# State-space layer, local attention and routed expert feed-forward over eight sequences

A Trainium2 kernel in raw Bass, and a series of changes to it. Each change is traced through the code, then its result is given.

The kernel carries eight sequences of 512 tokens through a state-space layer, windowed attention and sixteen passes of an eight-expert gated feed-forward. The feed-forward is the main loop of 32 chunks a pass: the tensor engine fills `pg` and `pu`, the scalar engine takes the tanh and copies the up product, the vector and Pool engines form the gated product in `h_b`, and the tensor engine accumulates it into `pd`. Each engine's `interleave` places generators such as `Ssm`, `Att` and `Head` in and between chunks by slot numbers measured in chunks. Slots fix only the program order on one engine; counted semaphores order the engines against each other. The side work shares PSUM through `Banks`, whose `take`, `fill` and `free` pass the single `side_ps` bank and the two `att_ps` banks from turn to turn.

## The inputs

The reference program's inputs, by name, type and shape:

~~~text
L0_attn_a_x: float32 [8, 512, 128]
L0_attn_a_W_in: float32 [128, 128]
L0_attn_a_Kx: float32 [64, 1, 3]
L0_attn_a_Kz: float32 [64, 1, 3]
L0_attn_a_W_xproj: float32 [24, 64]
L0_attn_a_W_dt: float32 [64, 8]
L0_attn_a_b_dt: float32 [64]
L0_attn_a_A_log: float32 [64, 8]
L0_attn_a_D: float32 [64]
L0_attn_a_W_out: float32 [128, 128]
L0_attn_b_Wq: float32 [128, 128]
L0_attn_b_bq: float32 [128]
L0_attn_b_Wk: float32 [128, 128]
L0_attn_b_bk: float32 [128]
L0_attn_b_Wv: float32 [128, 128]
L0_attn_b_bv: float32 [128]
L0_attn_b_Wo: float32 [128, 128]
L0_attn_b_bo: float32 [128]
L0_ffn_w_router: float32 [128, 8]
L0_ffn_w_gating: float32 [128, 8]
L0_ffn_w_gate: float32 [8, 128, 512]
L0_ffn_w_up: float32 [8, 128, 512]
L0_ffn_w_down: float32 [8, 512, 128]
~~~

## The kernel

This version passes the check below. Parts that the changes do not touch are left out, as marked.

~~~python
import contextlib
import numpy as np
import concourse.bass as bass
from concourse import mybir
from concourse.alu_op_type import AluOpType as ALU
F32 = mybir.dt.float32
F32R = mybir.dt.float32r
ACT = mybir.ActivationFunctionType
AX = mybir.AxisListType.X
B, L, D = 8, 512, 128
P = 128
TT = L // P
INNER, DSTATE, DTRANK = 64, 8, 8
KT = INNER * DSTATE // P
HEADS, HD = 16, 8
CHUNK, LEFT = 10, 25
QT = 100
NQT = -(-L // QT)
KW = QT + LEFT + 1
E, F = 8, 512
NCH = E * F // P
CPE = F // P
LAG = 4
EPS = 1e-5
NEG = -1e30
ORDER = [(0, 1), (1, 1), (2, 1)] + [p for b in range(3, B) for p in ((b - 3, 2), (b, 1))] + [(b, 2) for b in (5, 6, 7)]
MAIN_OF = {p: m for m, p in enumerate(ORDER)}
NM = len(ORDER)
NC = NCH * NM
SETUP = 40
NXB = 4
NH, NU_R = 8, 3
T_HEAD = [-9, 25] + [NCH * m - 8 for m in range(2, NM)]
T_END = [NCH * (m + 1) + LAG + 1.5 for m in range(NM)]
def _ssm_slots(i):
    if i == 0:
        return dict(ln=-33, win=-31, dt=-26, k=(-24, -21.5, -19, -16.5), y=-10.5)
    if i == 1:
        return dict(ln=1.5, win=3.5, dt=6, k=(9, 12, 15, 18), y=23.5)
    if i == 2:
        return dict(ln=30, win=32.5, dt=36, k=(40, 43, 46, 49), y=54.5)
    o = NCH * (2 * i - 4)
    return dict(ln=o - 8, win=o - 5, dt=o + 1, k=(o + 7, o + 13, o + 26, o + 32), y=o + 42)
T_SSM = [_ssm_slots(i) for i in range(B)]
T_ATT = [38 + 55 * b for b in range(B)]
ATT_PACE = [2.6] + [3.0] * (B - 2) + [2.5]
_COLS = {}
def _layout():
    at = 0
    for name, n in (("w_bc", 16), ("w_dtx", 128), ("w_dt", 128), ("w_q", 128), ("w_k", 128), ("w_v", 128),
                    ("w_in", 128), ("k_conv", 3),
                    ("b_dt", 1), ("a_log", KT), ("d_skip", 1), ("w_out_y", 128), ("w_out_z", 128),
                    ("w_route", 2 * E), ("b_q", 1), ("b_k", 1),
                    ("b_v", 1), ("w_o", 128), ("b_o", 128), ("ident", 128),
                    ("mask", KW), ("lo_ssm", 1), ("bc_sign", 1)):
        _COLS[name] = (at, n)
        at += n
    return at
NPACK = _layout()
NRAW = _COLS["w_in"][0]
def build(nc, x_d, pack_d, wg_d, wu_d, wd_d, out_d):
    ctx = contextlib.ExitStack()
    with ctx:
        def sb(name, shape, dt=F32):
            return ctx.enter_context(nc.sbuf_tensor(name, shape, dt))
        def sem(name):
            s = ctx.enter_context(nc.semaphore(name))
            sems.append(s)
            return s
        sems = []
        pack = sb("pack", [P, NPACK - NRAW])
        def pk(name):
            at, n = _COLS[name]
            return pack[:, at - NRAW:at - NRAW + n] if at >= NRAW else raw[:, at:at + n]
        wg = [sb(f"w_gate_{v}", [P, NCH, P], F32R) for v in ("hi", "lo")]
        wu = [sb(f"w_up_{v}", [P, NCH, P], F32R) for v in ("hi", "lo")]
        wd = sb("w_down", [P, NCH, P])
        wq = [sb(f"w_q_{v}", [P, P], F32R) for v in ("hi", "lo")]
        wk = [sb(f"w_k_{v}", [P, P], F32R) for v in ("hi", "lo")]
        wv = [sb(f"w_v_{v}", [P, P], F32R) for v in ("hi", "lo")]
        wbc = [sb(f"w_bc_{v}", [P, 2 * DSTATE], F32R) for v in ("hi", "lo")]
        wdt = [sb(f"w_dt_{v}", [P, P], F32R) for v in ("hi", "lo")]
        neg_a = sb("neg_a", [P, KT])
        half = sb("half", [P, TT])
        xb = [sb(f"x{i}", [P, TT, D]) for i in range(NXB)]
        xn_ffn = sb("ffn_rows", [P, TT, D])
        fx = [sb(f"ffn_x{s}", [P, L]) for s in range(2)]
        fxh = [sb(f"ffn_x_hi{s}", [P, L], F32R) for s in range(2)]
        fxl = [sb(f"ffn_x_lo{s}", [P, L], F32R) for s in range(2)]
        h_b = sb("h", [P, NH, L])
        u_b = sb("u", [P, NU_R, L])
        ln_buf = {k: (sb(f"bn6_{k}", [P, TT, 6]), sb(f"mv_{k}", [P, TT, 2]), sb(f"rstd_{k}", [P, TT]))
                  for k in ("ssm_ln", "att_ln", "ffn_ln")}
        lg = sb("route", [P, TT, 2, E])
        lmax = sb("route_max", [P, TT, 2])
        mix = [sb(f"mix{s}", [P, TT, E]) for s in range(2)]
        cws = sb("mix_sums", [P, TT, 4])
        arena = sb("arena", [P, 10, L])
        xb2, zb, delta, tot, cv, sxT = (arena[:, i, :] for i in range(6))
        btile, ctile = ([arena[:, i + s, :] for s in range(2)] for i in (6, 8))
        bc_t = sb("bc_rows", [2 * DSTATE, L])
        bc_d = [nc.dram_tensor(f"bc_spread{s}", (2 * DSTATE, L), F32, kind="Internal").ap() for s in range(2)]
        x_raw = arena[:, 3, :].rearrange("p (t d) -> p t d", t=TT)
        dec = arena[:, 4:6, :]
        xn_ssm = arena[:, 0, :].rearrange("p (t d) -> p t d", t=TT)
        raw = u_b[:, 1:3, :].rearrange("p a b -> p (a b)")[:, 0:NRAW]
        xs = sb("xs_lo", [P, L], F32R)[:, :]
        xsm = arena[:, 2, :].bitcast(F32R)
        NU = 8 * KW
        N_V, N_S = NQT * HEADS * 40, max(2 * NU, 4 * L)
        with contextlib.ExitStack() as shared:
            qk_s = shared.enter_context(nc.sbuf_tensor("qk_parts", [P, 2, 2, L], F32R))
        att_ar = sb("att_arena", [P, N_S + N_V + L + 2 * QT + 8])
        sel = att_ar[0:2 * DSTATE, 0:2 * DSTATE * INNER]
        s_u = [att_ar[:, i * NU:(i + 1) * NU].rearrange("p (r g k) -> p r g k", r=2, g=4) for i in range(2)]
        o1 = N_S
        v_t = att_ar[:, o1:o1 + N_V].rearrange("p (t h e) -> p t h e", t=NQT, e=40)
        v_w = att_ar[:, o1:o1 + N_V].rearrange("p (t g x) -> p t g x", t=NQT, g=4)
# ... lines 119 to 128 left out
        XW = L + 2
        with contextlib.ExitStack() as shared:
            ax = shared.enter_context(nc.sbuf_tensor("attn_x", [P, 2, XW], F32R))
# ... lines 132 to 136 left out
        pg = [ctx.enter_context(nc.psum_tensor(f"pg{i}", [P, L], F32)) for i in range(2)]
        pu = [ctx.enter_context(nc.psum_tensor(f"pu{i}", [P, L], F32)) for i in range(2)]
        pd = ctx.enter_context(nc.psum_tensor("pd", [P, L], F32))
        att_ps = [ctx.enter_context(nc.psum_tensor(f"att_ps{i}", [P, L], F32)) for i in range(2)]
        side_ps = [ctx.enter_context(nc.psum_tensor("side_ps", [P, L], F32))]
        packed, raw_loaded, stored = sem("packed"), sem("raw_loaded"), sem("stored")
        res_loaded = [sem(f"res_loaded{i}") for i in range(NXB)]
        w_loaded, wd_loaded = [sem(f"w_loaded{i}") for i in range(NH)], sem("wd_loaded")
        w_hi, w_lo, w_small, w_prep, wdt_full = sem("w_hi"), [sem("w_lo0"), sem("w_lo1")], sem("w_small"), sem("w_prep"), sem("wdt_full")
        pads_set, bias_full = sem("pads_set"), sem("bias_full")
        raw_packed, sel_set, bc_full = sem("raw_packed"), sem("sel_set"), sem("bc_full")
        g_full, u_full, gate_done, h_done = sem("g_full"), sem("u_full"), sem("gate_done"), sem("h_done")
        gated, u_done = sem("gated"), sem("u_done")
        down_done, summed = sem("down_done"), sem("summed")
        att_full, att_free = ([sem(f"att_{v}{i}") for i in range(2)] for v in ("full", "free"))
# ... lines 152 to 164 left out
            def __init__(self, eng, s):
                self.eng, self.s, self.n = eng, s, 0
            def count(self, ins):
                self.n += 1
                ins.then_inc(self.s, 1)
            def wait(self):
                self.eng.wait_ge(self.s, self.n)
            def __call__(self, ins):
                self.count(ins)
                self.wait()
        class Banks:
            def __init__(self, ps, full, free):
                self.banks, self.full, self.freed, self.n = ps, full, free, {}
            def at(self, name):
                u, n = self.n[name], len(self.banks)
                return u % n, u // n + 1
            def take(self, pe, name):
                u = self.n[name] = len(self.n)
                i, turn = self.at(name)
                if turn > 1:
                    pe.wait_ge(self.freed[i], turn - 1)
                return self.banks[i]
            def ps(self, name):
                return self.banks[self.at(name)[0]]
            def fill(self, ins, name):
                ins.then_inc(self.full[self.at(name)[0]], 1)
            def wait(self, eng, name):
                i, turn = self.at(name)
                eng.wait_ge(self.full[i], turn)
            def free(self, ins, name):
                ins.then_inc(self.freed[self.at(name)[0]], 1)
            def wait_free(self, eng, name):
                i, turn = self.at(name)
                eng.wait_ge(self.freed[i], turn)
        ab = Banks(att_ps, att_full, att_free)
        b = Banks(side_ps, side_full, side_free)
        def split3(out, w, x_parts, first=True, last=True):
            nc.tensor.matmul(out, w[0], x_parts[0], start=first, stop=False)
            nc.tensor.matmul(out, w[0], x_parts[1], start=False, stop=False)
            return nc.tensor.matmul(out, w[1], x_parts[0], start=False, stop=last)
        def tok(rows_d, i):
            return rows_d[i].rearrange("(t p) d -> p t d", p=P)
        def rows(x):
            return x[:, :, :].rearrange("p t d -> p (t d)")
        ident = pk("ident")
        def norm_dve(dve, link, kind, k, x, xn):
# ... lines 211 to 222 left out
        def norm_pool(pool, link, kind, k):
            stats, rstd_done, _ = ln_sems[kind]
            _, mv, rstd = ln_buf[kind]
            pool.wait_ge(stats, TT * (k + 1))
            link(nc.gpsimd.tensor_scalar(rstd[:, :], mv[:, :, 1], EPS, None, ALU.add))
            nc.gpsimd.tensor_tensor(rstd[:, :], rstd[:, :], half[:, :], ALU.pow).then_inc(rstd_done, 1)
        def norm_pe(pe, b, kind, k, name, xn):
            ps = b.take(pe, name)
            pe.wait_ge(ln_sems[kind][2], TT * (k + 1))
            for t in range(TT):
                last = nc.tensor.transpose(ps[:, t * P:(t + 1) * P], xn[:, t, :], ident)
            b.fill(last, name)
        class Head:
            @staticmethod
            def pe(pe, link, m):
                t0, slot = T_HEAD[m], m % 2
                yield t0 + 2.5
                norm_pe(pe, b, "ffn_ln", m, ("ln2", m), xn_ffn)
                yield t0 + 4.5
                name = ("route", m)
                ps = b.take(pe, name)
                pe.wait_ge(fx_f32, m + 1)
                for t in range(TT):
                    last = nc.tensor.matmul(ps[:, t * 2 * E:(t + 1) * 2 * E], fx[slot][:, t * P:(t + 1) * P],
                                            pk("w_route"), start=True, stop=True)
                b.fill(last, name)
            @staticmethod
            def act(act, link, m):
                t0, slot = T_HEAD[m], m % 2
                yield t0 + 3
                b.wait(act, ("ln2", m))
                ps = b.ps(("ln2", m))
                nc.scalar.copy(fx[slot][:, :], ps[:, :]).then_inc(fx_f32, 1)
                nc.scalar.copy(fxh[slot][:, :], ps[:, :]).then_inc(fx_hi, 1)
                yield t0 + 6
                b.wait_free(act, ("route", m))
                nc.scalar.activation(lg[:, :, 0, :], lg[:, :, 0, :], ACT.Exp).then_inc(route_exp, 1)
                nc.scalar.activation(lg[:, :, 1, :], lg[:, :, 1, :], ACT.Exp, scale=10.0).then_inc(route_exp, 1)
            @staticmethod
            def dve(dve, link, m):
                t0, slot = T_HEAD[m], m % 2
                cw = mix[slot]
                yield t0
# ... lines 266 to 290 left out
            def pool(pool, link, m):
                yield T_HEAD[m]
                norm_pool(pool, link, "ffn_ln", m)
        class Ssm:
            @staticmethod
            def pe(pe, link, i):
                at = T_SSM[i]
                yield at["ln"]
                norm_pe(pe, b, "ssm_ln", i, ("ln1", i), xn_ssm)
                yield at["win"]
                ps = b.take(pe, ("win", i))
                b.wait_free(pe, ("ln1", i))
                b.fill(nc.tensor.matmul(ps[:, :], pk("w_in"), sxT, start=True, stop=True), ("win", i))
                yield at["dt"]
                if i == 0:
                    pe.wait_ge(w_small, 1)
                pe.wait_ge(xs_done, i + 1)
                ps = b.take(pe, ("dt", i))
                for v in range(2):
                    last = nc.tensor.matmul(ps[:, :], wdt[v][:, :], xs, start=v == 0, stop=v == 1)
                b.fill(last, ("dt", i))
                ps = b.take(pe, ("bc", i))
                for v in range(2):
                    last = nc.tensor.matmul(ps[0:2 * DSTATE, :], wbc[v][:, :], xs, start=v == 0, stop=v == 1)
                b.fill(last, ("bc", i))
                if i == 0:
                    for k in range(KT):
                        yield at["k"][k] - 0.5
                        if k == 0:
                            b.wait_free(pe, ("bc", 0))
                            pe.wait_ge(sel_set, 1)
                        for row, bank, moved in ((2 * k, pg[k % 2], b_moved), (DSTATE + 2 * k, pu[k % 2], c_moved)):
                            if k >= 2:
                                pe.wait_ge(moved[k % 2], 16 * (k // 2))
# ... lines 325 to 337 left out
            def act(act, link, i):
                at = T_SSM[i]
                yield at["ln"] + 0.5
                b.wait(act, ("ln1", i))
                b.free(nc.scalar.copy(sxT, b.ps(("ln1", i))[:, :]), ("ln1", i))
                yield at["win"] + 2
                b.wait_free(act, ("win", i))
                nc.scalar.activation(xb2[0:INNER, :], cv[0:INNER, :], ACT.Silu).then_inc(silu_x, 1)
                nc.scalar.activation(xb2[INNER:P, :], cv[0:INNER, :], ACT.Silu).then_inc(silu_x, 1)
                nc.scalar.activation(zb[0:INNER, :], cv[INNER:P, :], ACT.Silu).then_inc(silu_x, 1)
                act.wait_ge(silu_x, 3 * i + 2)
                nc.scalar.activation(xsm, xb2, ACT.Copy, scale=pk("lo_ssm")).then_inc(xs_m, 1)
                yield at["dt"] + 0.5
                b.wait_free(act, ("dt", i))
                link.count(nc.scalar.activation(delta, delta, ACT.Exp))
                b.wait(act, ("bc", i))
                b.free(nc.scalar.activation(bc_t[:, :], b.ps(("bc", i))[0:2 * DSTATE, :], ACT.Tanh,
                                            scale=pk("bc_sign")[0:2 * DSTATE, :]), ("bc", i))
                link.wait()
                nc.scalar.activation(delta, delta, ACT.Ln, bias=1.0).then_inc(dt_soft, 1)
                for k in range(KT):
# ... lines 359 to 361 left out
                    if k >= 2:
                        act.wait_ge(y_part, KT * i + k - 1)
                    nc.scalar.activation(dec[:, k % 2, :], delta, ACT.Exp, scale=neg_a[:, k:k + 1]).then_inc(dec_exp, 1)
                    if i == 0:
                        act.wait_ge(bc_full, 2 * k + 1)
                        if k >= 2:
                            act.wait_ge(scan_done, k - 1)
                        nc.scalar.copy(btile[k % 2], pg[k % 2][:, :]).then_inc(b_moved[k % 2], 16)
                        act.wait_ge(bc_full, 2 * k + 2)
                        if k >= 2:
                            act.wait_ge(y_done, k - 1)
                        nc.scalar.copy(ctile[k % 2], pu[k % 2][:, :]).then_inc(c_moved[k % 2], 16)
            @staticmethod
            def dve(dve, link, i):
                at = T_SSM[i]
                x = rows(xb[i % NXB])
                yield at["ln"] - 2
                dve.wait_ge(raw_loaded, 16 * (i + 1))
                for _ in norm_dve(dve, link, "ssm_ln", i, x_raw, xn_ssm):
                    yield at["ln"] - 0.5
                yield at["win"] + 1
                b.wait(dve, ("win", i))
                ps, kc = b.ps(("win", i)), pk("k_conv")
                link(nc.vector.tensor_scalar(cv, ps[:, :], kc[:, 1:2], None, ALU.mult))
                link(nc.vector.scalar_tensor_tensor(cv[:, 1:L], ps[:, 0:L - 1], kc[:, 0:1], cv[:, 1:L], ALU.mult, ALU.add))
                b.free(nc.vector.scalar_tensor_tensor(cv[:, 0:L - 1], ps[:, 1:L], kc[:, 2:3], cv[:, 0:L - 1],
                                                      ALU.mult, ALU.add), ("win", i))
                yield at["win"] + 3
                dve.wait_ge(xs_m, i + 1)
                nc.vector.tensor_tensor(xs, xb2, xsm.bitcast(F32), ALU.subtract).then_inc(xs_done, 1)
                yield at["dt"] + 0.5
                b.wait(dve, ("dt", i))
                b.free(nc.vector.tensor_scalar(delta, b.ps(("dt", i))[:, :], pk("b_dt"), 20.0, ALU.add, ALU.min),
                       ("dt", i))
                yield at["dt"] + 1.5
                dve.wait_ge(dt_soft, i + 1)
                nc.vector.tensor_scalar(delta, delta, 1e-4, 1.0, ALU.max, ALU.min).then_inc(delta_done, 1)
                def scan(k):
                    d, bt = dec[:, k % 2, :], btile[k % 2]
                    dve.wait_ge(dec_exp, KT * i + k + 1)
                    link(nc.vector.tensor_scalar(d, d, 1e-4, 1.0, ALU.max, ALU.min))
                    dve.wait_ge(bx_done, KT * i + k + 1)
                    link(nc.vector.scalar_tensor_tensor(bt, d, 1.0, bt, ALU.subtract, ALU.mult))
                    nc.vector.tensor_tensor_scan(d, d, bt, 0.0, ALU.mult, ALU.add).then_inc(scan_done, 1)
                def total(k):
                    dve.wait_ge(y_part, KT * i + k + 1)
                    if k == 0:
                        ins = nc.vector.scalar_tensor_tensor(tot, xb2, pk("d_skip"), ctile[0], ALU.mult, ALU.add)
                    else:
                        dve.wait_ge(y_done, KT * i + k)
                        ins = nc.vector.tensor_tensor(tot, tot, ctile[k % 2], ALU.add)
                    ins.then_inc(y_done, 1)
# ... lines 414 to 430 left out
            def sp(sp, link, i):
                at = T_SSM[i]
                bc_r = bc_d[i % 2]
                yield at["dt"] + 1
                b.wait_free(sp, ("bc", i))
                sp.dma_start(bc_r, bc_t[:, :]).then_inc(bc_out, 16)
# ... lines 437 to 449 left out
            def pool(pool, link, i):
                at = T_SSM[i]
                yield at["ln"] - 2
                norm_pool(pool, link, "ssm_ln", i)
                def with_b(k):
                    pool.wait_ge(b_moved[k % 2], 16 * ((KT * i + k) // 2 + 1))
                    nc.gpsimd.tensor_tensor(btile[k % 2], btile[k % 2], xb2, ALU.mult).then_inc(bx_done, 1)
                def with_c(k):
                    pool.wait_ge(c_moved[k % 2], 16 * ((KT * i + k) // 2 + 1))
                    pool.wait_ge(scan_done, KT * i + k + 1)
                    nc.gpsimd.tensor_tensor(ctile[k % 2], ctile[k % 2], dec[:, k % 2, :], ALU.mult).then_inc(y_part, 1)
# ... lines 461 to 471 left out
        UNITS = [(i, p) for i in range(NQT) for p in range(2)]
        NUNIT = len(UNITS)
        def size(i):
            nq = min(QT, L - i * QT)
            left = LEFT if i else 0
            return nq, nq + left, i * QT - left, LEFT - left
        class Att:
            @staticmethod
            def at(j, n):
                return T_ATT[j] + 13.5 + n * ATT_PACE[j]
            @staticmethod
            def end(j):
                return Att.at(j, NUNIT + 1)
            @staticmethod
            def pe(pe, link, j):
# ... lines 487 to 507 left out
                def scores(n):
                    i, p = UNITS[n]
                    nq, nk, k0, _ = size(i)
                    nke = nk + nk % 2
                    for rr in range(2):
                        r, name = 2 * p + rr, ("s", j, n, rr)
                        ps = ab.take(pe, name)
                        for g in range(4):
                            last = nc.tensor.matmul(ps[0:nq, g * KW:g * KW + nke],
                                                    q3[32 * r:32 * r + 32, g, i * QT:i * QT + nq],
                                                    k3[32 * r:32 * r + 32, g, k0:k0 + nke], start=True, stop=True)
                        ab.fill(last, name)
# ... lines 520 to 561 left out
            def act(act, link, j):
                at, t0 = (lambda n: Att.at(j, n)), T_ATT[j]
                yield t0 + 4.5
                ab.wait(act, ("ln3", j))
                nc.scalar.copy(axh[:, 0:L], ab.ps(("ln3", j))[:, :]).then_inc(x_hi, 1)
                yield t0 + 6.5
                for w, v in enumerate("qk"):
# ... lines 569 to 571 left out
                for n in range(NUNIT):
# ... lines 573 to 576 left out
                    u = s_u[n % 2][0:nq, :, :, 0:nk]
                    nc.scalar.activation(u, u, ACT.Exp, scale=float(HD) ** -0.5).then_inc(s_exp, 1)
                    yield at(n + 5 / 3)
                    if n >= 1:
                        ab.wait(act, ("o", j, n - 1))
                    for rr in range(2):
                        name = ("t", j, n, rr)
                        ab.wait(act, name)
                        ps = ab.ps(name)[0:nk, 0:4 * QT].rearrange("p (g q) -> p g q", g=4)[:, :, 0:nq]
                        ab.free(nc.scalar.copy(pt_r[rr][0:nk, :, 0:nq], ps), name)
            @staticmethod
            def dve(dve, link, j):
# ... lines 589 to 629 left out
                def maxima(n):
                    nq, nk, _, _ = size(UNITS[n][0])
                    ab.wait_free(dve, ("s", j, n, 0))
                    ab.wait_free(dve, ("s", j, n, 1))
                    if n >= 1:
                        dve.wait_ge(s_sub, NUNIT * j + n)
                    nc.vector.reduce_max(smax[0:nq, :, :], s_u[n % 2][0:nq, :, :, 0:nk], AX).then_inc(s_max, 1)
                def normalised(n):
                    i, p = UNITS[n]
                    nq = size(i)[0]
                    name = ("o", j, n)
                    ab.wait(dve, name)
                    ps, to = ab.ps(name), attT[:, i * QT:i * QT + nq]
                    link(nc.vector.reciprocal(rinv[:, 0:nq], ps[:, P:P + nq]))
                    ab.free(nc.vector.tensor_tensor((to, att_part[:, 0:nq])[p], ps[:, 0:nq], rinv[:, 0:nq], ALU.mult), name)
                    if p == 1:
                        ab.wait_free(dve, ("o", j, n - 1))
                        ab.wait_free(dve, name)
                        nc.vector.tensor_tensor(to, to, att_part[:, 0:nq], ALU.add).then_inc(att_done, 1)
# ... lines 649 to 663 left out
            def sp(sp, link, j):
                for w, (v, dst, parts) in enumerate((("q", q3, (0, 0, 1, 1)), ("k", k3, (0, 1, 0, 1)))):
                    for g in range(4):
                        yield T_ATT[j] + 7 + 2 * w + 0.5 * g
                        if g == 0:
                            ab.wait_free(sp, (v, j))
                        for i, part in enumerate(parts):
                            sp.dma_start(dst[i::4, g, 0:L].bitcast(F32),
                                         qk_s[32 * g:32 * g + 32, w, part, :].bitcast(F32)).then_inc(qk_moved, 16)
# ... lines 673 to 694 left out
        def load_x(sp, link, i):
            if i:
                yield T_SSM[i]["ln"] - 3
                b.wait(sp, ("y", i - 1))
                sp.dma_start(x_raw[:, :, :], tok(x_d, i)).then_inc(raw_loaded, 16)
            else:
                yield -SETUP
            if i < NXB:
                sp.dma_start(xb[i][:, :, :], tok(x_d, i)).then_inc(res_loaded[i], 16)
        def store(sp, link, i):
            yield T_END[MAIN_OF[i, 2]]
            sp.wait_ge(summed, E * TT * (MAIN_OF[i, 2] + 1))
            sp.dma_start(tok(out_d, i), xb[i % NXB][:, :, :]).then_inc(stored, 16)
            if i + NXB < B:
                yield T_END[MAIN_OF[i, 2]] + 1.5
                sp.wait_ge(stored, 16 * (i + 1))
                sp.dma_start(xb[i % NXB][:, :, :], tok(x_d, i + NXB)).then_inc(res_loaded[i % NXB], 16)
        def w_part(j, v):
            return (wg, wu)[j // E][v][:, CPE * (j % E):CPE * (j % E + 1), :].rearrange("p a b -> p (a b)")
        def interleave(jobs, eng, link, step):
            streams = []
# ... lines 716 to 718 left out
            def run(c):
                while streams:
                    first = min(streams, key=lambda s: s[0])
                    if first[0] > c:
                        return
                    slot = next(first[1], None)
                    if slot is None:
                        streams.remove(first)
                    else:
                        first[0] = max(first[0], slot)
            for c in range(-SETUP, NC + LAG + 3):
                for _ in step(c) or ():
                    run(c)
                run(c + 0.5)
            run(10 ** 6)
        def downs(c):
            d = c - LAG
            return [x for x in ((d - 1, d), (d,), (d,), ())[(d - 1) % CPE] if 0 <= x < NC]
        with nc.Block() as block:
            @block.tensor
            def _(pe):
                def chunk(c):
                    if c < 0:
                        return
                    if c == 0:
                        pe.wait_ge(w_lo[0], E)
                        pe.wait_ge(w_lo[1], E)
                        pe.wait_ge(wd_loaded, 16 * E)
                        pe.wait_ge(pads_set, 10)
                    if c < NC:
                        m = c // NCH
                        if c % NCH == 0:
                            pe.wait_ge(fx_hi, m + 1)
                            b.wait_free(pe, ("ln2", m))
                        if c >= 2:
                            pe.wait_ge(gated, c - 1)
                        split3(pg[c % 2][:, :], [w[:, c % NCH, :] for w in wg],
                               (fxh[m % 2][:, :], fxl[m % 2][:, :])).then_inc(g_full, 1)
                    d = c - 1
                    if 0 <= d < NC:
                        m = d // NCH
                        if d >= 2:
                            pe.wait_ge(u_done, d - 1)
                        split3(pu[d % 2][:, :], [w[:, d % NCH, :] for w in wu],
                               (fxh[m % 2][:, :], fxl[m % 2][:, :])).then_inc(u_full, 1)
                    yield
                    for d in downs(c):
                        pe.wait_ge(h_done, d + 1)
                        if d % CPE == 0 and d:
                            pe.wait_ge(summed, TT * (d // CPE))
                        for t in range(TT):
                            last = nc.tensor.matmul(pd[:, t * P:(t + 1) * P], h_b[:, d % NH, t * P:(t + 1) * P],
                                                    wd[:, d % NCH, :], start=d % CPE == 0 and t == 0,
                                                    stop=d % CPE == CPE - 1 and t == TT - 1)
                        last.then_inc(down_done, 1)
                pe.wait_ge(packed, 16)
                pe.wait_ge(raw_packed, 16)
                nc.tensor.matmul(pg[0][:, 0:P], pk("w_dtx")[0:DTRANK, :], pk("w_dt")[0:DTRANK, :],
                                 start=True, stop=True).then_inc(wdt_full, 1)
                nc.tensor.matmul(pg[1][:, 0:P], pk("b_v").broadcast_to([P, P]), pk("w_o"),
                                 start=True, stop=True).then_inc(bias_full, 1)
                interleave([(Ssm.pe, i) for i in range(B)] + [(Att.pe, j) for j in range(B)] + [(Head.pe, m) for m in range(NM)], pe, None, chunk)
            @block.sync
            def _(sp):
                sp.dma_start(x_raw[:, :, :], tok(x_d, 0)).then_inc(raw_loaded, 16)
                sp.dma_start(pack[:, :], pack_d[:, NRAW:NPACK]).then_inc(packed, 16)
                sp.dma_start(raw, pack_d[:, 0:NRAW]).then_inc(raw_packed, 16)
                def chunk(c):
                    j = c + SETUP - 1
                    if 0 <= j < 2 * E:
                        if j >= NH:
                            sp.wait_ge(w_lo[j % 2], (j - NH) // 2 + 1)
                        sp.dma_start(h_b[:, j % NH, :], (wg_d, wu_d)[j // E][j % E]).then_inc(w_loaded[j % NH], 16)
                    e = c + SETUP - 1 - 2 * E
                    if 0 <= e < E:
                        sp.dma_start(wd[:, CPE * e:CPE * (e + 1), :],
                                     wd_d[e].rearrange("(c p) h -> p c h", p=P)).then_inc(wd_loaded, 16)
                interleave([(load_x, i) for i in range(B)] + [(store, i) for i in range(B)] + [(Ssm.sp, i) for i in range(1, B)]
                           + [(Att.sp, j) for j in range(B)], sp, None, chunk)
                sp.wait_ge(stored, 16 * B)
            @block.scalar
            def _(act):
                link = Chain(act, act_step)
                def split_w(j):
                    act.wait_ge(w_loaded[j % NH], 16 * (j // NH + 1))
                    nc.scalar.copy(w_part(j, 0), h_b[:, j % NH, :]).then_inc(w_hi, 1)
                def chunk(c):
                    if c < 0:
                        if 0 <= c + SETUP - 8 < 2 * E:
                            split_w(c + SETUP - 8)
                        return
                    if c < NC:
                        act.wait_ge(g_full, c + 1)
                        if c == 0:
                            act.wait_ge(w_lo[0], E)
                            act.wait_ge(w_lo[1], E)
                            act.wait_ge(w_small, 2)
                        if c >= NH:
                            act.wait_ge(down_done, c - NH + 1)
                        nc.scalar.activation(h_b[:, c % NH, :], pg[c % 2][:, :], ACT.Tanh,
                                             scale=0.5).then_inc(gate_done, 1)
                    d = c - 1
                    if 0 <= d < NC:
                        act.wait_ge(u_full, d + 1)
                        if d >= NU_R:
                            act.wait_ge(h_done, d - NU_R + 1)
                        nc.scalar.copy(u_b[:, d % NU_R, :], pu[d % 2][:, :]).then_inc(u_done, 1)
                    yield
                def small_weights(act, link, k):
                    yield -SETUP
                    act.wait_ge(w_prep, 1)
                    link(nc.scalar.activation(neg_a[:, :], neg_a[:, :], ACT.Exp, scale=-1.0))
                    nc.scalar.activation(neg_a[:, :], neg_a[:, :], ACT.Ln, bias=1.0).then_inc(w_prep, 1)
                interleave([(small_weights, 0)] + [(Ssm.act, i) for i in range(B)] + [(Att.act, j) for j in range(B)]
                           + [(Head.act, m) for m in range(NM)], act, link, chunk)
            @block.vector
            def _(dve):
                link = Chain(dve, dve_step)
                def weigh(e):
                    m = e // E
                    x = xb[ORDER[m][0] % NXB]
                    if e % E == 0:
                        dve.wait_ge(mix_ready, m + 1)
                    dve.wait_ge(down_done, CPE * (e + 1))
                    for t in range(TT):
                        if e:
                            dve.wait_ge(summed, TT * (e - 1) + t + 1)
                        nc.vector.scalar_tensor_tensor(x[:, t, :], pd[:, t * P:(t + 1) * P],
                                                       mix[m % 2][:, t, e % E:e % E + 1], x[:, t, :],
                                                       ALU.mult, ALU.add).then_inc(summed, 1)
                def split_w(j):
                    dve.wait_ge(w_hi, j + 1)
                    nc.vector.tensor_tensor(w_part(j, 1), h_b[:, j % NH, :], w_part(j, 0).bitcast(F32),
                                            ALU.subtract).then_inc(w_lo[1], 1)
                def chunk(c):
                    if c < 0:
                        j = c + SETUP - 8
                        if 0 <= j < 2 * E and j % 2:
                            split_w(j)
                        return
                    d = c - 1
                    if 0 <= d < NC:
                        h = h_b[:, d % NH, :]
                        dve.wait_ge(gate_done, d + 1)
                        nc.vector.scalar_tensor_tensor(h, h, 1.0, pg[d % 2][:, :], ALU.add,
                                                       ALU.mult).then_inc(gated, 1)
                    d = c - 1 - LAG
                    if d >= 0 and d % CPE == CPE - 1:
                        weigh(d // CPE)
                    yield
                def small_weights(dve, link, k):
                    def both(dst, src):
                        link(nc.vector.tensor_copy(dst[0], src))
                        link(nc.vector.tensor_tensor(dst[1], src, dst[0].bitcast(F32), ALU.subtract))
                    mv = ln_buf["att_ln"][1]
                    yield T_SSM[0]["ln"] - 1.5
                    dve.wait_ge(packed, 16)
                    link(nc.vector.tensor_scalar(mv[:, 0:TT, 0], pk("a_log"), -1.0, None, ALU.mult))
                    nc.vector.tensor_tensor(neg_a[:, :], mv[:, 0:TT, 0], pk("a_log"), ALU.max).then_inc(w_prep, 1)
                    nc.vector.tensor_copy(sel.rearrange("p (n i) -> p n i", i=INNER),
                                          ident[0:2 * DSTATE, 0:2 * DSTATE].unsqueeze(2)
                                          .broadcast_to([2 * DSTATE, 2 * DSTATE, INNER])).then_inc(sel_set, 1)
                    yield T_SSM[0]["ln"] + 0.5
                    dve.wait_ge(raw_packed, 16)
                    both([w[:, :] for w in wbc], pk("w_bc"))
                    dve.wait_ge(wdt_full, 1)
                    link(nc.vector.tensor_copy(u_b[:, 0, 0:P], pg[0][:, 0:P]))
                    both([w[:, :] for w in wdt], u_b[:, 0, 0:P])
                    dve.wait_ge(bias_full, 1)
                    link(nc.vector.tensor_tensor(pk("b_o"), pg[1][:, 0:P], pk("b_o"), ALU.add))
                    dve.wait_ge(w_prep, 2)
                    link(nc.vector.scalar_tensor_tensor(neg_a[:, :], pk("a_log"), 0.0, neg_a[:, :], ALU.max, ALU.add))
                    nc.vector.tensor_scalar(neg_a[:, :], neg_a[:, :], -1.0, -1e-4, ALU.mult, ALU.add).then_inc(w_small, 1)
                    dve.wait_ge(w_small, 1)
                    yield T_SSM[0]["y"]
                    both([w[:, :] for w in wq], pk("w_q"))
                    both([w[:, :] for w in wk], pk("w_k"))
                    link(nc.vector.tensor_copy(wv[0][:, :], pk("w_v")))
                    nc.vector.tensor_tensor(wv[1][:, :], pk("w_v"), wv[0][:, :].bitcast(F32), ALU.subtract).then_inc(w_small, 1)
                interleave([(small_weights, 0)] + [(Ssm.dve, i) for i in range(B)]
                           + [(Att.dve, j) for j in range(B)] + [(Head.dve, m) for m in range(NM)], dve, link, chunk)
            @block.gpsimd
            def _(pool):
                link = Chain(pool, pool_step)
                def split_w(j):
                    pool.wait_ge(w_hi, j + 1)
                    nc.gpsimd.tensor_tensor(w_part(j, 1), h_b[:, j % NH, :], w_part(j, 0).bitcast(F32),
                                            ALU.subtract).then_inc(w_lo[0], 1)
                def chunk(c):
                    if c < 0:
                        j = c + SETUP - 8
                        if 0 <= j < 2 * E and j % 2 == 0:
                            split_w(j)
                        return
                    d = c - 2
                    if 0 <= d < NC:
                        h = h_b[:, d % NH, :]
                        pool.wait_ge(gated, d + 1)
                        pool.wait_ge(u_done, d + 1)
                        nc.gpsimd.tensor_tensor(h, h, u_b[:, d % NU_R, :], ALU.mult).then_inc(h_done, 1)
                    yield
                nc.gpsimd.memset(half[:, :], -0.5).then_inc(pads_set, 1)
# ... lines 921 to 928 left out
                interleave([(Ssm.pool, i) for i in range(B)] + [(Att.pool, j) for j in range(B)]
                           + [(Head.pool, m) for m in range(NM)], pool, link, chunk)
        nc.all_engine_barrier()
        nums = sorted(s.num for s in sems)
        nc.gpsimd.sem_clear(range(nums[0], nums[-1] + 1))
        nc.all_engine_barrier()
def _pack(w):
    out = np.zeros((P, NPACK), np.float32)
    def put(name, a):
        at, n = _COLS[name]
        a = np.asarray(a)
        out[:a.shape[0], at:at + a.shape[1]] = a
# ... lines 941 to 968 left out
    put("bc_sign", np.repeat([1.0, -1.0], DSTATE)[:, None])
    return out
def kernel(**inputs):
    import concourse.bacc as bacc
    from concourse.bass_utils import run_bass_kernel_spmd as run
    w = {k: np.asarray(v) for k, v in inputs.items()}
    arrays = {"x": w["L0_attn_a_x"], "pack": _pack(w), "w_gate": w["L0_ffn_w_gate"],
              "w_up": w["L0_ffn_w_up"], "w_down": w["L0_ffn_w_down"]}
    nc = bacc.Bacc("TRN2", target_bir_lowering=False, num_devices=1, dynamic_dma_scratch_size=256)
    aps = [nc.dram_tensor("in_" + n, a.shape, F32, kind="ExternalInput").ap() for n, a in arrays.items()]
    out = nc.dram_tensor("out", (B, L, D), F32, kind="ExternalOutput").ap()
    build(nc, *aps, out)
    r = run(nc, [{"in_" + n: np.ascontiguousarray(a) for n, a in arrays.items()}], core_ids=[0])
    return r.results[0]["out"]
~~~

## The check

Each version is built for the chip and then run in the instruction-level simulator with its race detector on. The run must end, and the outputs must be finite and agree with the reference within bounds. A version can fail by a data race (a PSUM bank conflict among them), a semaphore race, a deadlock, NaN or inf, wrong values, a read of memory that it has not written, or a refusal by the build. The simulator fills memory that was never written with NaN and refuses most reads of bytes that still belong to an earlier tile.

## Change 1, to the kernel above

~~~diff
--- before.py
+++ after.py
@@ -36,7 +36,7 @@
     if i == 0:
         return dict(ln=-33, win=-31, dt=-26, k=(-24, -21.5, -19, -16.5), y=-10.5)
     if i == 1:
-        return dict(ln=1.5, win=3.5, dt=6, k=(9, 12, 15, 18), y=23.5)
+        return dict(ln=0, win=2.5, dt=5.5, k=(9, 12, 15, 18), y=23.5)
     if i == 2:
         return dict(ln=30, win=32.5, dt=36, k=(40, 43, 46, 49), y=54.5)
     o = NCH * (2 * i - 4)
~~~

The change moves the second sequence's `ln`, `win` and `dt` slots earlier by 1.5, 1 and 0.5 chunks and leaves its `k` and `y` slots alone. Two things are to be checked: whether `x_raw` and `xn_ssm` are refilled only after their last readers for the first sequence, and whether every engine meets the turns of the single `side_ps` bank in an order that can complete.

`tot` and `x_raw` share `arena[:, 3, :]`, and `load_x` refills it behind `b.wait(sp, ("y", i - 1))`; moving its slot from -1.5 to -3 leaves that wait in front of the DMA. `xn_ssm` shares `arena[:, 0, :]` with `xb2`. The vector engine hands it to `norm_dve` only once `raw_loaded` reaches 32, so behind the same wait. The Pool's `with_b` reads of `xb2` are counted in `bx_done`, which `scan(k)` awaits. Both refills hang on semaphores, not on slots.

On `side_ps` the tensor engine takes `("ln2", 0)` at -6.5, `("route", 0)` at -4.5, `("ln1", 1)` at 0, `("win", 1)` at 2.5, then `dt` and `bc` at 5.5, the old sequence. The scalar engine frees `ln1` at 0.5 and the vector engine frees `win` at 3.5.

The `bc` turn needs `dt` freed by the vector engine at slot 6, behind its chunk 6 wait for `gate_done` at 6. Scalar chunk 5 supplies that from `g_full` 6, with `u_full` 5, both issued in tensor chunk 5, ahead of slot 5.5. Every turn completes.

Verdict: it passes the check.

Result: the version passed the check.

## Change 2, to the kernel above

~~~diff
--- before.py
+++ after.py
@@ -751,14 +751,14 @@
                             pe.wait_ge(fx_hi, m + 1)
                             b.wait_free(pe, ("ln2", m))
                         if c >= 2:
-                            pe.wait_ge(gated, c - 1)
+                            pe.wait_ge(gate_done, c - 1)
                         split3(pg[c % 2][:, :], [w[:, c % NCH, :] for w in wg],
                                (fxh[m % 2][:, :], fxl[m % 2][:, :])).then_inc(g_full, 1)
                     d = c - 1
                     if 0 <= d < NC:
                         m = d // NCH
                         if d >= 2:
-                            pe.wait_ge(u_done, d - 1)
+                            pe.wait_ge(h_done, d - 1)
                         split3(pu[d % 2][:, :], [w[:, d % NCH, :] for w in wu],
                                (fxh[m % 2][:, :], fxl[m % 2][:, :])).then_inc(u_full, 1)
                     yield
~~~

The change makes the tensor engine wait on `gate_done` before refilling a `pg` bank and on `h_done` before refilling a `pu` bank. Two things are to be checked: whether `gate_done` at `c - 1` implies that every reader of `pg[c % 2]` has finished, and whether `h_done` at `d - 1` is reachable and implies that `pu[d % 2]` has been copied out.

In the main loop each `pg` bank has two readers. The scalar engine's Tanh reads it and raises `gate_done`; the vector engine then passes `dve.wait_ge(gate_done, d + 1)`, reads the same bank in its `scalar_tensor_tensor` and raises `gated`. At chunk 3 the tensor engine now waits for `gate_done` at 2, and the vector engine's d = 1 waits for 2 as well. One Tanh releases both, so the matmul into `pg[1]` is not ordered after the vector read of `pg[1]`.

Chunk 2 is spared: at slot 1.5 `norm_pe` waits for rows that the vector engine normalises at slot 1, behind its read of `pg[0]`. The next such slot, `win`, is 3.5, after chunk 3.

For `pu`, the Pool raises `h_done` to d - 1 only after `u_done` has reached d - 1, and its inputs come from earlier tensor chunks, so that wait is reachable and sufficient. On `pg[1]` two engines share one bank and quadrant, which the Trainium skill's "PSUM — Partial Sum Buffer" gives as a collision with corrupted reads.

Verdict: it fails with a data race.

Result: the version failed with a data race.

~~~text
PsumBankConflict: PSUM bank conflict (core 0): PE WRITE(pg1) and the earlier DVE READ(pg1) both use PSUM bank 1, partitions 0-31, and nothing orders them: the earlier instruction is DVE instruction #96 and engine PE is only synchronized with DVE instructions through #95. Two engines may not access one 2048-byte PSUM bank within the same 32-partition quadrant at the same time, reads included and whether or not their bytes overlap (here partitions 0-127 on DVE and 0-127 on PE): the bank is one single-ported RAM per partition and the hardware does not arbitrate. On trn2 the NEFF runs to completion and NRT reports TRAINIUM_NC_ERROR_TYPE_PSUM_COLLISION (NRT_EXEC_COMPLETED_WITH_ERR, code 1004), a colliding read can return corrupted data and a colliding Activation or DVE write is mostly dropped; measured for every pairing of a PE write, an Activation read or write and a DVE read or write in one block, clean across quadrants and across banks. Order the two with a semaphore wait, or put them on different banks. (neuron-cc's scheduler fences such pairs, in a pass concourse does not run; Tile serializes the accesses to each PSUM bank.)
[cut]
~~~

## Change 3, on top of change 1

~~~diff
--- before.py
+++ after.py
@@ -751,14 +751,14 @@
                             pe.wait_ge(fx_hi, m + 1)
                             b.wait_free(pe, ("ln2", m))
                         if c >= 2:
-                            pe.wait_ge(gated, c - 1)
+                            pe.wait_ge(gate_done, c - 1)
                         split3(pg[c % 2][:, :], [w[:, c % NCH, :] for w in wg],
                                (fxh[m % 2][:, :], fxl[m % 2][:, :])).then_inc(g_full, 1)
                     d = c - 1
                     if 0 <= d < NC:
                         m = d // NCH
                         if d >= 2:
-                            pe.wait_ge(u_done, d - 1)
+                            pe.wait_ge(h_done, d - 1)
                         split3(pu[d % 2][:, :], [w[:, d % NCH, :] for w in wu],
                                (fxh[m % 2][:, :], fxl[m % 2][:, :])).then_inc(u_full, 1)
                     yield
~~~

The change swaps two waits of the tensor engine, from `gated` to `gate_done` ahead of writing `pg` and from `u_done` to `h_done` ahead of writing `pu`. Two things are to be checked: whether `h_done` at `d - 1` can be reached and covers the copy out of `pu[d % 2]`, and whether `gate_done` at `c - 1` covers all reads of `pg[c % 2]`.

The Pool raises `h_done` for chunk d - 2 only after `pool.wait_ge(u_done, d + 1)` has passed for that chunk, so `h_done` at d - 1 covers the scalar copy out of `pu[d % 2]`. In tensor chunk c it is asked for at c - 2, which the Pool supplies in its chunk c - 1 from `gated` and `u_done` at c - 2. Those rest on products of tensor chunk c - 2, so the wait is reachable.

`pg[c % 2]` is read by the Tanh, which raises `gate_done`, and then by the vector engine's `scalar_tensor_tensor`, which raises `gated`. At chunk 2 the tensor engine waits for `gate_done` at 1; the vector engine's d = 0 waits for 1 too. The first Tanh releases both.

In the version it starts from, `ln` is 0, so `norm_pe` waits for rows normalised at slot -0.5, ahead of the vector read of `pg[0]` in chunk 1. The tensor engine's next slot is `win` at 2.5, after chunk 2. The matmul into `pg[0]` is therefore unordered against that read of the same bank, a collision by the Trainium skill's "PSUM — Partial Sum Buffer".

Verdict: it fails with a data race.

Result: the version failed with a data race.

~~~text
PsumBankConflict: PSUM bank conflict (core 0): PE WRITE(pg0) and the earlier DVE READ(pg0) both use PSUM bank 0, partitions 0-31, and nothing orders them: the earlier instruction is DVE instruction #95 and engine PE is only synchronized with DVE instructions through #94. Two engines may not access one 2048-byte PSUM bank within the same 32-partition quadrant at the same time, reads included and whether or not their bytes overlap (here partitions 0-127 on DVE and 0-127 on PE): the bank is one single-ported RAM per partition and the hardware does not arbitrate. On trn2 the NEFF runs to completion and NRT reports TRAINIUM_NC_ERROR_TYPE_PSUM_COLLISION (NRT_EXEC_COMPLETED_WITH_ERR, code 1004), a colliding read can return corrupted data and a colliding Activation or DVE write is mostly dropped; measured for every pairing of a PE write, an Activation read or write and a DVE read or write in one block, clean across quadrants and across banks. Order the two with a semaphore wait, or put them on different banks. (neuron-cc's scheduler fences such pairs, in a pass concourse does not run; Tile serializes the accesses to each PSUM bank.)
[cut]
~~~
